# A change to a kernel

A Trainium2 kernel in Tile for eight cores. Each change is traced through the code before it is run; then its result is given, and at the end why.

## The reference

~~~python
import numpy as np
import jax
import jax.numpy as jnp
def _softmax(x, axis=-1):
    return jax.nn.softmax(x, axis=axis)
def _gelu(x):
    return jax.nn.gelu(x, approximate=True)
def _silu(x):
    return jax.nn.silu(x)
def _sigmoid(x):
    return jax.nn.sigmoid(x)
def _layernorm(x, axis=-1, eps=1e-05):
    m = jnp.mean(x, axis=axis, keepdims=True)
    v = jnp.var(x, axis=axis, keepdims=True)
    return (x - m) / jnp.sqrt(v + eps)
def _scatter_add(tgt, idx, src, axis=0):
    return tgt.at[idx].add(src)
def _segment_sum(src, seg, n):
    return jax.ops.segment_sum(src, seg, n)
kernel_name = 'mk_xattn_ffn_d1_seqx_r8_871bef'
def setup_float32(seed: int=0):
    np.random.seed(seed)
    _w = jnp.asarray
    def _rec_inputs():
        import jax
        import jax.numpy as jnp
        _rk = jax.random.key(0)
        x = -0.0002928 + 1 * jax.random.normal(jax.random.fold_in(_rk, 1), (1, 1024, 128), jnp.float32)
        _lenS = 1024 - jax.random.randint(jax.random.fold_in(_rk, 7), (1,), 0, max(1, 1024 // 4) + 1, jnp.int32)
        _lenS2 = 6404 - jax.random.randint(jax.random.fold_in(_rk, 8), (1,), 0, max(1, 6404 // 4) + 1, jnp.int32)
        _ctx_768P = jax.random.normal(jax.random.fold_in(_rk, 11), (1, 16, 96), jnp.float32)
        _ctx_768c = jax.random.dirichlet(jax.random.fold_in(_rk, 511), 0.3 * jnp.ones((16,), jnp.float32), (1, 6404))
        _ctx_768t = jnp.einsum('bsk,bkd->bsd', _ctx_768c, _ctx_768P)
        _ctx_768t = _ctx_768t * jax.lax.rsqrt(jnp.mean(jnp.square(_ctx_768t)) + 1e-12) * 0.953939
        ctx_768 = 2.09791e-05 + 1.00001 * (_ctx_768t + 0.3 * jax.random.normal(jax.random.fold_in(_rk, 611), (1, 6404, 96), jnp.float32))
        return (x, ctx_768)
    x, ctx_768 = _rec_inputs()
    def _L0_xattn_setup():
        import jax, jax.numpy as jnp
        import numpy as np
        H = 8
        D = 64
        SCALE = D ** (-0.5)
        key = jax.random.key(0)
        ks = jax.random.split(key, 7)
        B, Nq, Nkv = (2, 256, 256)
        Cq, Ck, I = (128, 96, H * D)
        return {'x': jax.random.normal(ks[0], (B, Nq, Cq), jnp.float32), 'context': jax.random.normal(ks[1], (B, Nkv, Ck), jnp.float32), 'Wq': jax.random.normal(ks[2], (Cq, I), jnp.float32) * Cq ** (-0.5), 'Wk': jax.random.normal(ks[3], (Ck, I), jnp.float32) * Ck ** (-0.5), 'Wv': jax.random.normal(ks[4], (Ck, I), jnp.float32) * Ck ** (-0.5), 'Wo': jax.random.normal(ks[5], (I, Cq), jnp.float32) * I ** (-0.5), 'bo': jnp.zeros((Cq,), jnp.float32)}
    _L0_xattn_all = _L0_xattn_setup()
    _L0_xattn_in = {k: v for k, v in _L0_xattn_all.items() if k in ('Wq', 'Wk', 'Wv', 'Wo', 'bo')}
    del _L0_xattn_all
    def _L0_ffn_setup():
        import jax, jax.numpy as jnp
        import numpy as np
        from jax import lax
        T, B, I, M, O = (32, 64, 128, 128, 128)
        def _xavier(key, shape):
            fan_out, fan_in = shape
            limit = float(np.sqrt(6.0 / (fan_in + fan_out)))
            return jax.random.uniform(key, shape, jnp.float32, -limit, limit)
        key = jax.random.key(0)
        ks = jax.random.split(key, 9)
        x = jax.random.normal(ks[0], (T, B, I), jnp.float32)
        return {'x': x, 'wf': _xavier(ks[1], (M, I)), 'uf': _xavier(ks[2], (M, M)), 'bf': jnp.zeros((M,), jnp.float32), 'wi': _xavier(ks[3], (M, I)), 'ui': _xavier(ks[4], (M, M)), 'bi': jnp.zeros((M,), jnp.float32), 'wc': _xavier(ks[5], (M, I)), 'uc': _xavier(ks[6], (M, M)), 'bc': jnp.zeros((M,), jnp.float32), 'wo': _xavier(ks[7], (O, I)), 'uo': _xavier(ks[8], (O, M)), 'bo': jnp.zeros((O,), jnp.float32), 'in_c': jnp.zeros((M,), jnp.float32)}
    _L0_ffn_all = _L0_ffn_setup()
    _L0_ffn_in = {k: v for k, v in _L0_ffn_all.items() if k in ('wf', 'uf', 'bf', 'wi', 'ui', 'bi', 'wc', 'uc', 'bc', 'wo', 'uo', 'bo', 'in_c')}
    del _L0_ffn_all
    return {'x': x, 'ctx_768': ctx_768, 'L0_xattn_Wq': _L0_xattn_in['Wq'], 'L0_xattn_Wk': _L0_xattn_in['Wk'], 'L0_xattn_Wv': _L0_xattn_in['Wv'], 'L0_xattn_Wo': _L0_xattn_in['Wo'], 'L0_xattn_bo': _L0_xattn_in['bo'], 'L0_ffn_wf': _L0_ffn_in['wf'], 'L0_ffn_uf': _L0_ffn_in['uf'], 'L0_ffn_bf': _L0_ffn_in['bf'], 'L0_ffn_wi': _L0_ffn_in['wi'], 'L0_ffn_ui': _L0_ffn_in['ui'], 'L0_ffn_bi': _L0_ffn_in['bi'], 'L0_ffn_wc': _L0_ffn_in['wc'], 'L0_ffn_uc': _L0_ffn_in['uc'], 'L0_ffn_bc': _L0_ffn_in['bc'], 'L0_ffn_wo': _L0_ffn_in['wo'], 'L0_ffn_uo': _L0_ffn_in['uo'], 'L0_ffn_bo': _L0_ffn_in['bo'], 'L0_ffn_in_c': _L0_ffn_in['in_c']}
def reference_float32(x, ctx_768, L0_xattn_Wq, L0_xattn_Wk, L0_xattn_Wv, L0_xattn_Wo, L0_xattn_bo, L0_ffn_wf, L0_ffn_uf, L0_ffn_bf, L0_ffn_wi, L0_ffn_ui, L0_ffn_bi, L0_ffn_wc, L0_ffn_uc, L0_ffn_bc, L0_ffn_wo, L0_ffn_uo, L0_ffn_bo, L0_ffn_in_c):
    import jax
    import jax.numpy as jnp
    def _L0_xattn_ref(x, context, Wq, Wk, Wv, Wo, bo):
        import jax, jax.numpy as jnp
        import numpy as np
        H = 8
        D = 64
        SCALE = D ** (-0.5)
        B, Nq, _ = x.shape
        Nkv = context.shape[1]
        q = (x @ Wq).reshape(B, Nq, H, D)
        k = (context @ Wk).reshape(B, Nkv, H, D)
        v = (context @ Wv).reshape(B, Nkv, H, D)
        sim = jnp.einsum('bihd,bjhd->bhij', q, k) * SCALE
        attn = jax.nn.softmax(sim, axis=-1)
        out = jnp.einsum('bhij,bjhd->bihd', attn, v).reshape(B, Nq, H * D)
        return out @ Wo + bo
    def _L0_ffn_ref(x, wf, uf, bf, wi, ui, bi, wc, uc, bc, wo, uo, bo, in_c):
        import jax, jax.numpy as jnp
        import numpy as np
        from jax import lax
        T, B, I, M, O = (32, 64, 128, 128, 128)
        def _xavier(key, shape):
            fan_out, fan_in = shape
            limit = float(np.sqrt(6.0 / (fan_in + fan_out)))
            return jax.random.uniform(key, shape, jnp.float32, -limit, limit)
        batch = x.shape[1]
        c0 = jnp.broadcast_to(in_c, (batch, in_c.shape[0]))
        def step(c, xt):
            ft = jax.nn.sigmoid(xt @ wf.T + c @ uf.T + bf)
            it = jax.nn.sigmoid(xt @ wi.T + c @ ui.T + bi)
            gt = jnp.tanh(xt @ wc.T + c @ uc.T + bc)
            c = ft * c + it * gt
            return (c, None)
        c_final, _ = lax.scan(step, c0, x)
        h = jnp.tanh(jnp.einsum('tbi,oi->tbo', x, wo) + c_final @ uo.T + bo)
        return h
    x = x + _L0_xattn_ref(_layernorm(x, axis=-1), ctx_768, L0_xattn_Wq, L0_xattn_Wk, L0_xattn_Wv, L0_xattn_Wo, L0_xattn_bo)
    x = x + _L0_ffn_ref(_layernorm(x, axis=-1), L0_ffn_wf, L0_ffn_uf, L0_ffn_bf, L0_ffn_wi, L0_ffn_ui, L0_ffn_bi, L0_ffn_wc, L0_ffn_uc, L0_ffn_bc, L0_ffn_wo, L0_ffn_uo, L0_ffn_bo, L0_ffn_in_c)
    return x
_drawn_inputs = setup_float32
def setup_float32(seed=0):
    import zlib
    import numpy as np
    out = dict(_drawn_inputs(seed))
    spreads = {'L0_xattn_bo': (0.0, 0.1),
     'L0_ffn_bf': (0.0, 2.0),
     'L0_ffn_bi': (0.0, 0.8),
     'L0_ffn_bc': (0.0, 0.524),
     'L0_ffn_bo': (0.0, 0.1),
     'L0_ffn_in_c': (0.0, 0.278)}
    factors = {'L0_ffn_wf': 6.303, 'L0_ffn_uf': 22.306, 'L0_ffn_ui': 8.0, 'L0_ffn_uc': 3.558}
    for name, (base, spread) in spreads.items():
        noise = np.random.default_rng([zlib.crc32(name.encode()), seed]).standard_normal(out[name].shape)
        drawn = base * np.exp(spread * noise) if base else spread * noise
        out[name] = jnp.asarray(drawn.astype(out[name].dtype))
    for name, factor in factors.items():
        out[name] = (out[name] * factor).astype(out[name].dtype)
    return out
def setup_inputs():
    return {k: jnp.asarray(v).astype(jnp.bfloat16) for k, v in setup_float32(0).items()}
def reference(**inputs):
    out = reference_float32(**{k: v.astype(jnp.float32) for k, v in inputs.items()})
    return jax.tree.map(lambda v: v.astype(jnp.bfloat16), out)
~~~

## The kernel

This version passes the check below.

~~~python
import concourse.bass as bass
from concourse import mybir
FP = mybir.dt.float32
BF = mybir.dt.bfloat16
ACT = mybir.ActivationFunctionType
ALU = mybir.AluOpType
H, DH, C, CK, NQ = 8, 64, 128, 96, 128
NKV = 6404
NT = 50
NL = NKV - NT * 128
EPS = 1e-5
E1 = 0.03564453125
E2 = 0.003082275390625
L_MIN, L_MAX = 1e-25, 1e30
ALL_GOOD = 0x44800000
PET = 8
def input_shard_spec():
    return {"x": (None, ("core_a", "core_b", "hbm"), None)}
def kernel(tc, ins, outs):
    nc = tc.nc
    out = outs[0]
    ctx = ins["ctx_768"][0]
    E = mybir.EngineType
    with tc.sbuf_pool(name="const", bufs=1) as cp, tc.sbuf_pool(name="work", bufs=1) as wp, \
         tc.sbuf_pool(name="pt", bufs=5) as ptp, \
         tc.manual_schedule(engines={E.PE, E.Activation, E.DVE, E.Pool, E.SP}):
        x_sb = cp.tile([128, C + 2], BF, name="x_sb")
        wq_sb = cp.tile([C, 512], BF, name="wq_sb")
        wk_sb = cp.tile([CK, 512], BF, name="wk_sb")
        wv_sb = cp.tile([CK, 512], BF, name="wv_sb")
        wo_sb = cp.tile([128, 4, C], BF, name="wo_sb")
        ctxv = cp.tile([128, NT, CK + 1], BF, name="ctxv")
        lw = cp.tile([128, 8, 128], BF, name="lw")
        rows = cp.tile([128, 6, 128], BF, name="rows")
        c0b = cp.tile([128, 1], BF, name="c0b")
        lrow = cp.tile([NL, CK], BF, name="lrow")
        ctxl = cp.tile([64, CK + 1], BF, name="ctxl")
        ident = cp.tile([128, 128], BF, name="ident")
        mhalf = cp.tile([128, 1], FP, name="mhalf")
        ones = cp.tile([128, 128], BF, name="ones")
        fill = cp.tile([128, 512], BF, name="fill")
        ctxF = cp.tile([CK, NL + NT * 128], BF, name="ctxF")
        ctxT = ctxF[:, NL:].rearrange("p (t k) -> p t k", k=128)
        lT = ctxF[:, 0:NL]
        ctx_r = ctx[0:NT * 128, :].rearrange("(p t) d -> p t d", t=NT)
        def load_ctx(eng, a, b):
            eng.dma_start(out=ctxv[:, a:b, 0:CK], in_=ctx_r[:, a:b, :])
        nc.sync.dma_start(out=wq_sb[:], in_=ins["L0_xattn_Wq"][:, :])
        nc.scalar.dma_start(out=x_sb[:, 0:C], in_=ins["x"][0])
        nc.sync.dma_start(out=wk_sb[:], in_=ins["L0_xattn_Wk"][:, :])
        nc.scalar.dma_start(out=lrow[:], in_=ctx[NT * 128:NKV, :])
        nc.vector.memset(fill[:], 0.0)
        nc.vector.memset(mhalf[:], -0.5)
        nc.vector.memset(ctxv[:, :, CK:CK + 1], 1.0)
        nc.vector.memset(ones[:], 1.0)
        nc.vector.memset(ctxl[:], 0.0)
        nc.vector.memset(x_sb[:, C:C + 1], E1)
        nc.vector.memset(x_sb[:, C + 1:C + 2], E2)
        nc.gpsimd.memset(ident[:], 0.0)
        nc.gpsimd.affine_select(out=ident[:], in_=ident[:], pattern=[[-1, 128]], compare_op=ALU.not_equal,
                                fill=1.0, base=0, channel_multiplier=1)
        for a, b in [(0, 4), (4, 8)]:
            load_ctx(nc.sync, a, b)
        nc.sync.dma_start(out=wv_sb[:], in_=ins["L0_xattn_Wv"][:, :])
        nc.sync.dma_start(out=wo_sb[:], in_=ins["L0_xattn_Wo"][:, :].rearrange("(b p) c -> p b c", p=128))
        for a, b in [(8, 16), (16, 32), (32, 50)]:
            load_ctx(nc.sync, a, b)
        warm = wp.tile([128, 1], FP, name="warm")
        nc.scalar.activation(out=warm[:], in_=mhalf[:], func=ACT.Exp)
        def ln_stats(src, tag):
            st = wp.tile([128, 6], FP, name="st" + tag)
            mv = wp.tile([128, 2], FP, name="mv" + tag)
            rs = wp.tile([128, 1], FP, name="rs" + tag)
            nc.vector.bn_stats(out=st[:], in_=src)
            nc.vector.bn_aggr(out=mv[:], in_=st[:])
            ve = wp.tile([128, 1], FP, name="ve" + tag)
            nc.vector.tensor_scalar_add(ve[:], mv[:, 1:2], EPS)
            nc.gpsimd.tensor_tensor(out=rs[:], in0=ve[:], in1=mhalf[:], op=ALU.pow)
            return mv, rs
        def ln_apply(dst, src, mv, rs):
            nc.vector.tensor_scalar(out=dst, in0=src, scalar1=mv[:, 0:1], scalar2=rs[:],
                                    op0=ALU.subtract, op1=ALU.mult)
        wqT = [cp.tile([128, 2, C], BF, name="wqT%d" % i) for i in range(2)]
        wkT = cp.tile([128, 4, CK], BF, name="wkT")
        A = [cp.tile([C, 4, CK], BF, name="A%d" % r) for r in range(2)]
        qT = [cp.tile([CK, 512], BF, name="qT%d" % r) for r in range(2)]
        pre = tc.psum_pool(name="pre", bufs=1)
        pp = pre.__enter__()
        pct = [pp.tile([128, 1024], BF, name="pct%d" % i) for i in range(2)]
        pwq = [pp.tile([128, 1024], BF, name="pwq%d" % i) for i in range(2)]
        pxd = pp.tile([128, 512], FP, name="pxd")
        pwk = pp.tile([128, 8, 128], BF, name="pwk")
        pq = [pp.tile([128, 512], FP, name="pq%d" % i) for i in range(2)]
        pa = [pwq[r][:].bitcast(FP) for r in range(2)]
        def spin(n, w=128):
            for _ in range(n):
                nc.tensor.matmul(pxd[:, 0:w], lhsT=fill[:, 0:128], rhs=fill[:, 0:w], start=True, stop=True)
        spin(4, 512)
        spin(1)
        for i in range(2):
            for b in range(2):
                nc.tensor.transpose(pwq[i][:, b * C:(b + 1) * C], wq_sb[:, (2 * i + b) * 128:(2 * i + b + 1) * 128], ident[:])
            nc.scalar.copy(wqT[i][:].rearrange("p b c -> p (b c)"), pwq[i][:, 0:2 * C])
        spin(1)
        for b in range(4):
            nc.tensor.transpose(pwk[:, b, 0:CK], wk_sb[:, b * 128:(b + 1) * 128], ident[0:CK, 0:CK])
        spin(5)
        mv1, rs1 = ln_stats(x_sb[:, 0:C], "1")
        xn = wp.tile([128, C], BF, name="xn")
        xnT = wp.tile([128, 128], BF, name="xnT")
        nc.vector.tensor_scalar_mul(wkT[:], pwk[:, 0:4, 0:CK], DH ** -0.5)
        for b in range(4):
            for r in range(2):
                nc.tensor.matmul(pa[r][:, b * CK:(b + 1) * CK], lhsT=wqT[b // 2][64 * r:64 * r + 64, b % 2, :],
                                 rhs=wkT[64 * r:64 * r + 64, b, :], start=True, stop=True)
        ln_apply(xn[:], x_sb[:, 0:C], mv1, rs1)
        pxn = pq[1][:].bitcast(BF)[:, 0:128]
        nc.tensor.transpose(pxn, xn[:], ident[:])
        nc.scalar.copy(A[0][:].rearrange("p b d -> p (b d)"), pa[0][:, 0:4 * CK])
        nc.vector.tensor_copy(xnT[:], pxn)
        nc.vector.tensor_copy(A[1][:].rearrange("p b d -> p (b d)"), pa[1][:, 0:4 * CK])
        nc.tensor.transpose(pct[1][0:CK, 0:NL], lrow[:], ident[0:NL, 0:NL])
        for t in range(2):
            nc.tensor.transpose(pct[1][0:CK, NL + t * 128:NL + (t + 1) * 128], ctxv[:, t, 0:CK], ident[:])
        nc.scalar.copy(ctxF[:, 0:NL + 256], pct[1][0:CK, 0:NL + 256])
        spin(2)
        for r in range(2):
            for b in range(4):
                nc.tensor.matmul(pq[r][0:CK, b * NQ:(b + 1) * NQ], lhsT=A[r][:, b, :], rhs=xnT[:], start=True, stop=True)
            if r == 0:
                nc.scalar.copy(qT[0][:], pq[0][0:CK, :])
                for t in range(2, PET):
                    nc.tensor.transpose(pct[0][0:CK, (t - 2) * 128:(t - 1) * 128], ctxv[:, t, 0:CK], ident[:])
            else:
                nc.vector.tensor_copy(qT[1][:], pq[1][0:CK, :])
        nc.vector.tensor_copy(ctxT[:, 2:PET, :].rearrange("p t k -> p (t k)"), pct[0][0:CK, 0:128 * (PET - 2)])
        def scores_left(r):
            for j in range(4 * r, 4 * r + 4):
                nc.tensor.matmul(pct[1][:].bitcast(FP)[:, NL * j:NL * j + NL], lhsT=qT[r][:, (j % 4) * NQ:(j % 4 + 1) * NQ],
                                 rhs=lT, start=True, stop=True)
        p0 = [ptp.tile([128, 512], BF, name="p0%d" % r, bufs=1) for r in range(2)]
        plq = ptp.tile([128, 32], BF, name="plq", bufs=1)
        pl = ptp.tile([64, NQ], BF, name="pl", bufs=1)
        for r in range(2):
            nc.tensor.matmul(pq[r][:], lhsT=ctxT[:, 0, :], rhs=qT[r][:], start=True, stop=True)
            nc.scalar.activation(out=p0[r][:], in_=pq[r][:], func=ACT.Exp)
            scores_left(r)
        nc.scalar.activation(out=plq[:], in_=pct[1][:].bitcast(FP)[:, 0:NL * H], func=ACT.Exp)
        pre.__exit__(None, None, None)
        for i, n in enumerate(("wf", "wi", "wc", "wo", "uf", "ui", "uc", "uo")):
            nc.sync.dma_start(out=lw[:, i, :], in_=ins["L0_ffn_" + n][:, :])
        nc.gpsimd.memset(rows[:], 0.0)
        for i, n in enumerate(("L0_ffn_bf", "L0_ffn_bi", "L0_ffn_bc", "L0_ffn_bo", "L0_xattn_bo")):
            nc.sync.dma_start(out=rows[0:1, i, :], in_=ins[n][:].unsqueeze(0))
        nc.sync.dma_start(out=c0b[:], in_=ins["L0_ffn_in_c"][:].unsqueeze(1))
        for g in range(2):
            for j in range(4):
                p0l = 32 * g + 16 * g + NL * j
                nc.sync.dma_start(out=ctxl[p0l:p0l + NL, 0:CK], in_=ctx[NT * 128:NKV, :])
        mask = cp.tile([64, 4], BF, name="mask")
        ctxlv = cp.tile([64, 4, CK + 1], BF, name="ctxlv")
        nc.gpsimd.memset(mask[:], 1.0)
        nc.gpsimd.memset(ctxl[:, CK:CK + 1], 1.0)
        for g in range(2):
            nc.gpsimd.affine_select(out=mask[32 * g:32 * g + 32, :], in_=mask[32 * g:32 * g + 32, :], pattern=[[-NL, 4]],
                                    compare_op=ALU.is_ge, fill=0.0, base=-16 * g, channel_multiplier=1)
            nc.gpsimd.affine_select(out=mask[32 * g:32 * g + 32, :], in_=mask[32 * g:32 * g + 32, :], pattern=[[NL, 4]],
                                    compare_op=ALU.is_ge, fill=0.0, base=NL - 1 + 16 * g, channel_multiplier=-1)
        nc.gpsimd.tensor_tensor(out=ctxlv[:], in0=ctxl[:].unsqueeze(1).to_broadcast([64, 4, CK + 1]),
                                in1=mask[:].unsqueeze(2).to_broadcast([64, 4, CK + 1]), op=ALU.mult)
        wvT = cp.tile([128, 4, CK], BF, name="wvT")
        W = cp.tile([CK, H, C], BF, name="W")
        accx = tc.psum_pool(name="acc", bufs=1, reuse_waits="tile")
        sx = tc.psum_pool(name="ps", bufs=3, reuse_waits="tile")
        accp = accx.__enter__()
        for i in range(2):
            accp.tile([128, 512], FP, name="hold%d" % i, tag="acc%d" % i)
        psp = sx.__enter__()
        def fold_a():
            for i in range(3):
                for j in range(4):
                    nc.vector.transpose(wvT[32 * j:32 * j + 32, :, 32 * i:32 * i + 32],
                                        wv_sb[32 * i:32 * i + 32, :].rearrange("p (b m) -> p b m", b=4)[:, :, 32 * j:32 * j + 32])
        def fold_b():
            pw2 = psp.tile([CK, 2, 4, C], FP, name="pw2", tag="s")
            for b in range(4):
                for r in range(2):
                    nc.tensor.matmul(pw2[:, r, b, :], lhsT=wvT[64 * r:64 * r + 64, b, :],
                                     rhs=wo_sb[64 * r:64 * r + 64, b, :], start=True, stop=True)
            nc.vector.tensor_copy(W[:, 0:4, :], pw2[:, 0])
            nc.vector.tensor_copy(W[:, 4:8, :], pw2[:, 1])
        def scores(t, split=False):
            s = psp.tile([128, H * NQ], FP, name="s", tag="s")
            for r in range(2):
                nc.tensor.matmul(s[:, r * 512:r * 512 + 512], lhsT=ctxT[:, t, :], rhs=qT[r][:], start=True, stop=True)
            if split:
                p2 = [ptp.tile([128, 512], BF, name="p2%d" % r, bufs=1) for r in range(2)]
                for r in range(2):
                    nc.scalar.activation(out=p2[r][:], in_=s[:, r * 512:r * 512 + 512], func=ACT.Exp)
                return lambda j: p2[j // 4][:, (j % 4) * NQ:(j % 4 + 1) * NQ]
            p = ptp.tile([128, H * NQ], BF, name="p", tag="p")
            nc.scalar.activation(out=p[:], in_=s[:], func=ACT.Exp)
            return lambda j: p[:, j * NQ:(j + 1) * NQ]
        acc = []
        def av(t, p, first, last, again=False, half=(0, 1)):
            if first and not again:
                acc.extend(accp.tile([128, 4, CK + 1], FP, name="acc%d" % i, tag="acc%d" % i) for i in range(2))
            if t == NT:
                for g in half:
                    nc.tensor.matmul(acc[g][:], lhsT=p[32 * g:32 * g + 32, :], rhs=ctxlv[32 * g:32 * g + 32],
                                     start=False, stop=False, skip_group_check=True)
                return
            for j in [4 * g + b for g in half for b in range(4)]:
                nc.tensor.matmul(acc[j // 4][:, j % 4, :], lhsT=p(j), rhs=ctxv[:, t, :],
                                 start=(first and j % 4 == 0), stop=last, skip_group_check=True)
        lwT = cp.tile([128, 8, 128], BF, name="lwT")
        c0 = cp.tile([128, 1], FP, name="c0")
        c0B = cp.tile([128, 128], BF, name="c0B")
        def dve_ctx(a, b):
            for i in range(4):
                for j in range(3):
                    nc.vector.transpose(ctxT[32 * j:32 * j + 32, a:b, 32 * i:32 * i + 32],
                                        ctxv[32 * i:32 * i + 32, a:b, 32 * j:32 * j + 32])
        def dve_weights():
            for i in range(4):
                for j in range(4):
                    nc.vector.transpose(lwT[32 * j:32 * j + 32, :, 32 * i:32 * i + 32],
                                        lw[32 * i:32 * i + 32, :, 32 * j:32 * j + 32])
            for a, b in ((0, 2), (4, 6), (7, 8)):
                nc.vector.tensor_scalar_mul(lwT[:, a:b, :], lwT[:, a:b, :], 0.5)
            nc.vector.tensor_scalar_mul(rows[0:1, 0:2, :], rows[0:1, 0:2, :], 0.5)
            nc.vector.tensor_copy(c0[:], c0b[:])
            nc.vector.tensor_copy(c0B[:], c0b[:].to_broadcast([128, 128]))
            nc.vector.tensor_scalar(out=uoc[:], in0=lwT[:, 7, :], scalar1=c0[:], scalar2=None, op0=ALU.mult)
        Wc = cp.tile([CK, H, C], BF, name="Wc")
        uoc = cp.tile([128, 128], BF, name="uoc")
        dmean = cp.tile([128, 128], BF, name="dmean")
        wm = cp.tile([CK, H], FP, name="wm")
        bm = cp.tile([1, 1], FP, name="bm")
        def dve_centre():
            nc.vector.tensor_reduce(out=wm[:], in_=W[:], axis=mybir.AxisListType.X, op=ALU.add)
            nc.vector.scalar_tensor_tensor(out=Wc[:], in0=wm[:].unsqueeze(2).to_broadcast([CK, H, C]), scalar=-1.0 / C, in1=W[:],
                                           op0=ALU.mult, op1=ALU.add)
            nc.vector.tensor_scalar(out=dmean[:], in0=ident[:], scalar1=mv1[:, 0:1], scalar2=-1.0, op0=ALU.mult, op1=ALU.mult)
            nc.vector.tensor_reduce(out=bm[:], in_=rows[0:1, 4, :], axis=mybir.AxisListType.X, op=ALU.add)
            nc.vector.tensor_scalar_mul(bm[:], bm[:], -1.0 / C)
            nc.vector.tensor_scalar(out=rows[0:1, 5, :], in0=rows[0:1, 4, :], scalar1=bm[0:1, :], scalar2=None, op0=ALU.add)
        def left_keys():
            for i in range(4):
                for g in range(2):
                    nc.vector.transpose(pl[32 * g:32 * g + 32, 32 * i:32 * i + 32], plq[32 * i:32 * i + 32, :])
        order = list(range(NT))
        LA = 3
        ps = {0: lambda j: p0[j // 4][:, (j % 4) * NQ:(j % 4 + 1) * NQ]}
        jobs = {0: lambda: dve_ctx(8, 11), 1: lambda: (left_keys(), dve_ctx(11, 14)), 2: lambda: dve_ctx(14, 20),
                3: lambda: dve_ctx(20, 26), 13: fold_a, 14: lambda: dve_ctx(26, 32), 22: fold_b,
                23: lambda: dve_ctx(32, 38), 24: lambda: dve_ctx(38, 44), 25: lambda: dve_ctx(44, 50), 26: dve_weights, 27: dve_centre}
        N = len(order)
        for k in range(N):
            if k > 0:
                ps[k] = scores(order[k], split=(k == N - 1))
            if k in jobs:
                jobs[k]()
            if k == 1:
                av(0, ps[0], True, False, half=(0,))
            elif k == LA:
                av(0, ps.pop(0), True, False, True, half=(1,))
            elif k > LA:
                av(order[k - LA], ps.pop(k - LA), False, False)
            if k == 24:
                av(NT, pl, False, False)
        y = wp.tile([128, C], BF, name="y")
        res = wp.tile([128, C], FP, name="res")
        ht = wp.tile([128, C], FP, name="ht")
        ok = wp.tile([128, H], BF, name="ok")
        good = wp.tile([1, 1], FP, name="good")
        def finish(ta, tag, fast):
            pr = ta[:, 0, 0:C + 2]
            pg = ta[:, 1, 0:384].rearrange("p (i q) -> p i q", i=3)
            tb = psp.tile([128, 2, 512], FP, name="tb" + tag, tag="s")
            tcc = psp.tile([128, 2, 512], FP, name="tcc" + tag, tag="s")
            pg1 = tcc[:, 1, 0:128]
            pu = tb[:, 1, 0:C]
            pok = tcc[0:1, 1, 128:128 + H]
            po = [tb[:, 0, 0:128].bitcast(BF), None, tcc[:, 0, 0:128].bitcast(BF), None]
            rec8 = wp.tile([128, H], FP, name="rec8" + tag)
            rec = [rec8[:, 0:4], rec8[:, 4:8]]
            oh = [wp.tile([128, 2, CK], BF, name="oh%d" % i + tag) for i in range(4)]
            ohT = [wp.tile([CK, 2, 128], BF, name="ohT%d" % i + tag) for i in range(4)]
            def norm(i):
                j = (2 * i) % 4
                nc.vector.tensor_tensor(out=oh[i][:], in0=acc[i // 2][:, j:j + 2, 0:CK],
                                        in1=rec[i // 2][:, j:j + 2].unsqueeze(2).to_broadcast([128, 2, CK]), op=ALU.mult)
            def flip(i):
                for b in range(2):
                    nc.tensor.transpose(po[i][0:CK, b * 128:(b + 1) * 128], oh[i][:, b, :], ident[:])
            def proj(i, dst, w, last=False):
                for b in range(2):
                    nc.tensor.matmul(dst, lhsT=ohT[i][:, b, :], rhs=w[:, 2 * i + b, :], start=False, stop=(last and b == 1))
            prc = pr[:, 0:C]
            nc.tensor.matmul(pr, lhsT=ident[:], rhs=x_sb[:], start=True, stop=False)
            nc.tensor.matmul(prc, lhsT=dmean[:], rhs=ones[:], start=False, stop=False)
            nc.tensor.matmul(prc, lhsT=ones[:], rhs=rows[:, 5, :], start=False, stop=False)
            nc.vector.reciprocal(rec[0], acc[0][:, :, CK])
            norm(0)
            for b in range(2):
                nc.scalar.activation(out=oh[1][:, b, :], in_=acc[0][:, 2 + b, 0:CK], func=ACT.Copy, scale=rec8[:, 2 + b:3 + b])
            nc.vector.reciprocal(rec[1], acc[1][:, :, CK])
            norm(2)
            norm(3)
            td = accp.tile([128, 512], FP, name="td" + tag, tag="acc0")
            dm = accp.tile([128, 512], FP, name="dm" + tag, tag="acc1")
            po[1], po[3] = td[:, 0:128].bitcast(BF), dm[:, 0:128].bitcast(BF)
            def stir(n, w=384):
                for _ in range(n if fast else 0):
                    nc.tensor.matmul(dm[:, 128:128 + w], lhsT=fill[:, 0:128], rhs=fill[:, 0:w], start=True, stop=True)
            flip(0)
            for i in range(3):
                nc.tensor.matmul(pg[:, i, :], lhsT=lwT[:, 4 + i, :], rhs=c0B[:], start=(i == 0), stop=False,
                                 skip_group_check=True)
                nc.tensor.matmul(pg[:, i, :], lhsT=rows[:, i, :], rhs=ones[:], start=False, stop=False,
                                 skip_group_check=True)
            flip(2)
            flip(1)
            flip(3)
            nc.scalar.copy(ohT[0][:].rearrange("p b q -> p (b q)"), po[0][0:CK, 0:256])
            nc.vector.tensor_copy(ohT[2][:].rearrange("p b q -> p (b q)"), po[2][0:CK, 0:256])
            nc.scalar.copy(ohT[1][:].rearrange("p b q -> p (b q)"), po[1][0:CK, 0:256])
            nc.vector.tensor_copy(ohT[3][:].rearrange("p b q -> p (b q)"), po[3][0:CK, 0:256])
            if fast:
                nc.vector.tensor_scalar(out=ok[:], in0=rec8[:], scalar1=1.0 / L_MAX, scalar2=None, op0=ALU.is_ge)
                nc.vector.scalar_tensor_tensor(out=ok[:], in0=rec8[:], scalar=1.0 / L_MIN, in1=ok[:], op0=ALU.is_le, op1=ALU.mult)
            for i in (0, 2, 1, 3):
                proj(i, prc, Wc, i == 3)
            sq = wp.tile([128, C + 2], BF, name="sq" + tag)
            ms = wp.tile([128, 1], FP, name="ms" + tag)
            rs2 = wp.tile([128, 1], FP, name="rs2" + tag)
            xc = wp.tile([128, C], BF, name="xc" + tag)
            x2n = wp.tile([128, C], BF, name="x2n" + tag)
            nc.scalar.activation(out=sq[:], in_=pr, func=ACT.Square, scale=C ** -0.5, accum_out=ms[:])
            if fast:
                nc.gpsimd.tensor_tensor(out=rs2[:], in0=ms[:], in1=mhalf[:], op=ALU.pow)
            else:
                nc.scalar.sqrt(rs2[:], ms[:])
                nc.vector.reciprocal(rs2[:], rs2[:])
            nc.vector.tensor_copy(xc[:], prc)
            nc.tensor.matmul(pu, lhsT=ident[:], rhs=x_sb[:, 0:C], start=True, stop=False)
            nc.tensor.matmul(pu, lhsT=ones[:], rhs=rows[:, 4, :], start=False, stop=False)
            for i in range(4):
                proj(i, pu, W, i == 3)
            nc.tensor.matmul(pg1, lhsT=ones[:], rhs=rows[:, 3, :], start=True, stop=False)
            nc.tensor.matmul(pg1, lhsT=c0B[:], rhs=lwT[:, 7, :], start=False, stop=False)
            if fast:
                nc.tensor.matmul(pok, lhsT=ones[:, 0:1], rhs=ok[:], start=False, stop=True, skip_group_check=True)
            stir(2)
            nc.scalar.copy(res[:], pu)
            nc.vector.tensor_scalar(out=x2n[:], in0=xc[:], scalar1=rs2[:], scalar2=None, op0=ALU.mult)
            if fast:
                nc.vector.tensor_reduce(out=good[:], in_=pok, axis=mybir.AxisListType.X, op=ALU.add)
            p6 = td[:, 128:192].bitcast(BF)
            nc.tensor.transpose(p6, x2n[:], ident[:])
            x2T = wp.tile([128, 128], BF, name="x2T" + tag)
            nc.vector.tensor_copy(x2T[:], p6)
            stir(1, 256)
            for i in (1, 2, 0):
                nc.tensor.matmul(pg[:, i, :], lhsT=lwT[:, i, :], rhs=x2T[:], start=False, stop=True, skip_group_check=True)
            nc.tensor.matmul(pg1, lhsT=x2T[:], rhs=lwT[:, 3, :], start=False, stop=False)
            stir(2)
            gf = wp.tile([128, 128], BF, name="gf" + tag)
            gi = wp.tile([128, 2, 128], FP, name="gi" + tag)
            ig = wp.tile([128, 128], BF, name="ig" + tag)
            nc.scalar.activation(out=gi[:], in_=pg[:, 1:3, :], func=ACT.Tanh)
            nc.scalar.activation(out=gf[:], in_=pg[:, 0, :], func=ACT.Tanh)
            nc.vector.scalar_tensor_tensor(out=ig[:], in0=gi[:, 0, :], scalar=1.0, in1=gi[:, 1, :], op0=ALU.add, op1=ALU.mult)
            nc.tensor.matmul(pg1, lhsT=gf[:], rhs=uoc[:], start=False, stop=False)
            nc.tensor.matmul(pg1, lhsT=ig[:], rhs=lwT[:, 7, :], start=False, stop=True)
            nc.scalar.activation(out=ht[:], in_=pg1, func=ACT.Tanh)
        ta = psp.tile([128, 2, 512], FP, name="ta", tag="s")
        for g in range(2):
            for k in range(N - LA, N):
                av(order[k], ps[k], False, k == N - 1, half=(g,))
        finish(ta, "", True)
        n_good = nc.values_load(good[:].bitcast(mybir.dt.int32), engines=(E.PE, E.Activation, E.DVE), min_val=0, max_val=ALL_GOOD)
        with tc.If(n_good < ALL_GOOD):
            GT = 8
            groups = [(a, min(a + GT, NT)) for a in range(0, NT, GT)]
            mx = wp.tile([128, H, len(groups)], FP, name="mx")
            mneg = wp.tile([128, H], FP, name="mneg")
            mhi = wp.tile([128, H], BF, name="mhi")
            mhf = wp.tile([128, H], FP, name="mhf")
            mlo = wp.tile([128, H], FP, name="mlo")
            dneg = [[wp.tile([128, 4, NQ], BF, name="dneg%d%d" % (i, r)) for r in range(2)] for i in range(2)]
            for j in range(H):
                qj = qT[j // 4][:, (j % 4) * NQ:(j % 4 + 1) * NQ]
                for g, (a, b) in enumerate(groups):
                    s = psp.tile([128, GT * 128], FP, name="sm", tag="s")
                    n = (b - a) * 128
                    for u in range(a, b, 4):
                        v = min(u + 4, b)
                        nc.tensor.matmul(s[:, (u - a) * 128:(v - a) * 128], lhsT=qj,
                                         rhs=ctxT[:, u:v, :].rearrange("p t k -> p (t k)"), start=True, stop=True)
                    if b == NT:
                        nc.tensor.matmul(s[:, n:n + NL], lhsT=qj, rhs=lT, start=True, stop=True)
                        n += NL
                    nc.vector.tensor_reduce(out=mx[:, j, g:g + 1], in_=s[:, 0:n], axis=mybir.AxisListType.X, op=ALU.max)
            nc.vector.tensor_reduce(out=mneg[:], in_=mx[:], axis=mybir.AxisListType.X, op=ALU.max)
            nc.vector.tensor_scalar_mul(mneg[:], mneg[:], -1.0)
            nc.vector.tensor_copy(mhi[:], mneg[:])
            nc.vector.tensor_copy(mhf[:], mhi[:])
            nc.vector.tensor_sub(mlo[:], mneg[:], mhf[:])
            for j in range(H):
                for i, m in enumerate((mhf, mlo)):
                    nc.vector.tensor_scalar(out=dneg[i][j // 4][:, j % 4, :], in0=ident[:], scalar1=m[:, j:j + 1], scalar2=None,
                                            op0=ALU.mult)
            acc[:] = [accp.tile([128, 4, CK + 1], FP, name="bcc%d" % i, tag="acc%d" % i) for i in range(2)]
            for k, t in enumerate(list(range(45)) + [NT] + list(range(45, NT))):
                s = psp.tile([128, H * NQ], FP, name="sx", tag="s")
                if t == NT:
                    plqx = ptp.tile([128, 32], BF, name="plqx", bufs=1)
                    plx = ptp.tile([64, NQ], BF, name="plx", bufs=1)
                    for j in range(H):
                        nc.tensor.matmul(s[:, NL * j:NL * j + NL], lhsT=qT[j // 4][:, (j % 4) * NQ:(j % 4 + 1) * NQ], rhs=lT,
                                         start=True, stop=True)
                    for j in range(H):
                        nc.scalar.activation(out=plqx[:, NL * j:NL * j + NL], in_=s[:, NL * j:NL * j + NL], func=ACT.Exp,
                                             bias=mneg[:, j:j + 1])
                    for i in range(4):
                        for g in range(2):
                            nc.vector.transpose(plx[32 * g:32 * g + 32, 32 * i:32 * i + 32], plqx[32 * i:32 * i + 32, :])
                    av(t, plx, False, False)
                    continue
                for r in range(2):
                    sr = s[:, r * 512:r * 512 + 512]
                    nc.tensor.matmul(sr, lhsT=ctxT[:, t, :], rhs=qT[r][:], start=True, stop=False)
                    for i in range(2):
                        nc.tensor.matmul(sr, lhsT=ones[:], rhs=dneg[i][r][:].rearrange("p j q -> p (j q)"), start=False, stop=(i == 1))
                p = ptp.tile([128, H * NQ], BF, name="px", tag="p")
                nc.scalar.activation(out=p[:], in_=s[:], func=ACT.Exp)
                av(t, lambda j: p[:, j * NQ:(j + 1) * NQ], k == 0, k == N, True)
            tax = psp.tile([128, 2, 512], FP, name="tax", tag="s")
            finish(tax, "x", False)
        nc.vector.tensor_add(y[:], ht[:], res[:])
        sx.__exit__(None, None, None)
        accx.__exit__(None, None, None)
        every = wp.tile([128, 8, C], BF, name="every")
        with tc.collective(replica_groups=[list(range(8))], shared_outs=[every[:]], sems=1) as cc:
            (recv,) = cc.sems
            cc.remote_dma_broadcast_einops(every[:], y[:], remote_sem=recv, repeat="R (a j) f -> S (R a) j f", sizes={"j": 8})
            cc.wait_inc(recv, 16, acquire=[every[:]])
        nc.sync.dma_start(out=out[0].rearrange("(p j) f -> p j f", j=8), in_=every[:])
~~~

## The check

Each version is built for the chip and then run in the instruction-level simulator with its race detector on. The run must end, and the outputs must be finite and agree with the reference within bounds. A version can fail by a data race, a semaphore race, a deadlock, NaN or inf, wrong values, a read of memory that it has not written, or a refusal by the build. The simulator fills memory that was never written with NaN and refuses most reads of bytes that still belong to an earlier tile. Tile gives a tile its slot at its first write; tiles of one tag take their slots in the order in which the code first writes them, while other ready work may be reordered; a deadlock over slots is found when the kernel is built. The race detector takes semaphore waits and drains, with what follows from them, as order. Queue order serves between TensorE's matmuls and transposes, except in the row-tile case below; on another engine it does not order a compute instruction's write after an earlier compute instruction's read, whatever the distance. It also counts as data races, when nothing orders them, two engines on one PSUM bank and 32-partition quadrant, reads included; two matmuls from different row tiles of one tiling mode into one bank and quadrant; and two Pool instructions in which different Q7 cores both read or both write the same 16 partitions, the cores being counted from each operand's start partition. A wait on an engine's compute instruction covers its earlier compute instructions. Most reads of SBUF or PSUM bytes last written under another tensor's name are refused, padding included.

## Change 1, to the kernel above

~~~diff
--- before.py
+++ after.py
@@ -1,5 +1,7 @@
 import concourse.bass as bass
 from concourse import mybir
+from concourse.libnrt import PhysicalAddress
+from concourse.replica_groups import get_dma_mask_from_physical, logical_to_physical_core_id
 FP = mybir.dt.float32
 BF = mybir.dt.bfloat16
 ACT = mybir.ActivationFunctionType
@@ -442,9 +444,17 @@
         nc.vector.tensor_add(y[:], ht[:], res[:])
         sx.__exit__(None, None, None)
         accx.__exit__(None, None, None)
-        every = wp.tile([128, 8, C], BF, name="every")
-        with tc.collective(replica_groups=[list(range(8))], shared_outs=[every[:]], sems=1) as cc:
+        gath = nc.dram_tensor("gath", [8, NQ * C], BF)
+        with tc.collective(replica_groups=[list(range(8))], shared_outs=[gath[:, :]], sems=1) as cc:
             (recv,) = cc.sems
-            cc.remote_dma_broadcast_einops(every[:], y[:], remote_sem=recv, repeat="R (a j) f -> S (R a) j f", sizes={"j": 8})
-            cc.wait_inc(recv, 16, acquire=[every[:]])
-        nc.sync.dma_start(out=out[0].rearrange("(p j) f -> p j f", j=8), in_=every[:])
+            for arm in tc.SwitchCoreId([E.Pool], n=256):
+                first = arm.logical - arm.logical % 8
+                phys = [logical_to_physical_core_id(first + r, arm.node_id_4) for r in range(8)]
+                masks = [get_dma_mask_from_physical(p, phys[0]) for p in phys]
+                root = PhysicalAddress.from_phys(phys[0])
+                r = arm.logical % 8
+                cc.remote_dma(gath[r, :].rearrange("(p f) -> p f", p=NQ), y[:], remote_sem=recv, pid=root.pnc, routing_id=root.rid,
+                              dma_engine_mask=masks[r])
+                if r == 0:
+                    cc.wait_inc(recv, sum(m.bit_count() for m in masks), acquire=[gath[:, :]])
+        nc.sync.dma_start(out=out[0].rearrange("(r q) f -> r (q f)", r=8), in_=gath[:, :])
~~~

### Trace

1. Inventory of the diff.
 - Imports: `PhysicalAddress`, `get_dma_mask_from_physical`, `logical_to_physical_core_id`. No memory is touched.
 - `every`, an SBUF tile [128, 8, 128] BF, goes. `gath`, a DRAM tensor [8, 16384] BF, comes and is the new `shared_outs`.
 - The broadcast from every core to all eight is replaced by one `cc.remote_dma` per core, in a `SwitchCoreId` arm on Pool, from `y` into `gath[r, :]` at `root`.
 - `cc.wait_inc(recv, 16, ...)` becomes a wait for the sum of the mask bit counts, in the arm with `r == 0` only.
 - The last `nc.sync.dma_start` reads `gath` instead of `every`, with a new rearrangement of `out`. It stands outside the switch.

2. Shapes. `NQ * C` is 128 * 128 = 16384. `gath[r, :].rearrange("(p f) -> p f", p=NQ)` is [128, 128], the shape of `y`, and both sides are BF, so no cast occurs. The final DMA views `out[0]`, [1024, 128], as [8, 16384], which equals `gath`. Each row is 32 KiB and contiguous. Each operand of a copy is SBUF or DRAM, with no PSUM involved.

3. Does the new layout put rows where the old one put them? The old pattern places row 8a + j of rank R at partition 16R + a, column block j, and the output map sends that to row 8(16R + a) + j = 128R + 8a + j. The new code puts row p of rank r at element p * 128 of row r, and then at output row 128r + p. For r = 0, p = 0 both give 0; for r = 3, p = 17 both give 401; for r = 7, p = 127 both give 1023. The order is preserved.

4. Does the switch choose consistent ranks? At logical 0, `first` is 0 and r is 0. At logical 5, `first` is 0 and r is 5. At logical 255, `first` is 248 and r is 7. All eight arms of a group compute the same `phys` list and the same `root`. The destination is the root's memory in each case, because `pid=root.pnc` and `routing_id=root.rid` come from `phys[0]`.

5. Is `y` ready? It is written by `nc.vector.tensor_add(y[:], ht[:], res[:])` and read on Pool's queue by the remote DMA. That is a tracked read after write on a tile, with a semaphore supplied by the dataflow. `y` has its own allocation in `wp` and is not rewritten later. No reuse hazard follows.

6. Does the count agree with the old 16? The passing code waits for 16 with eight senders, hence 2 per sender. The new wait is `sum(m.bit_count() for m in masks)`, with sender r using `masks[r]`, so it is 16 again if each mask has two bits. The Trainium skill's DMA page says each participating engine's last descriptor makes a strongly ordered +1 write, but it also says that software generation posts from all 16 engines. How `remote_dma` applies `dma_engine_mask` lies in the helper, which is not printed. By construction sender and receiver use the same masks, including `masks[0]` for the root's own copy. No mismatch is shown.

7. Can the root's wait be met while one row is missing? The threshold is the sum of all eight contributions, each sent once, and `recv` has one use. Reaching the sum needs every contribution. No increment is met by a second wait, and none is cleared in the printed code.

8. Can the root deadlock? Its own remote DMA is issued before the wait in its arm, and the other cores wait for nothing from it inside theirs beyond the collective's readiness. Arms 1 to 7 have no wait on `recv`. No cycle appears.

9. Is the root's final read ordered? `acquire=[gath[:, :]]` sits on Pool's wait, and the SP DMA reads `gath` after it. The DRAM tensor is the acquired operand, so the read has a producer to wait on. On the root, all 8 rows are present before the copy.

10. What do the other seven cores read? The final line is unconditional: `nc.sync.dma_start(out=..., in_=gath[:, :])`. Consider core 1. Its arm sends `y` to row 1 of the root's `gath`, not to its own. No core addresses core 1's `gath`, because each `pid` is `root.pnc`. No local write to it exists either: no memset, no DMA, and no broadcast from the root back. Core 4 and core 7 are the same, with r = 4 and r = 7.

11. Could the allocation be one shared buffer, so that core 1 reads the root's rows? `nc.dram_tensor("gath", ...)` is an ordinary tensor of each core's program, and a physical destination had to be given to reach the root's copy. Even were it shared, arms 1 to 7 have no wait on `recv`, so their copy could start before the rows land. Neither reading supplies ordered data to those cores. In the old code each core received `every` and waited for 16, so each wrote a complete `out`.

12. What follows from the read? Memory never written holds NaN in the simulator. A DMA from DRAM to DRAM does no arithmetic, so the NaN goes straight to `out` on cores 1 to 7. There is no output shard specification that limits the result to core 0, while the old code wrote a full copy on each core. Whether the check inspects only the root's `out` is not in the printed lines; that is the one way for this to be harmless.

13. Other places. Removing `every` frees SBUF. No crossbar DMA transpose exists in the kernel, so the skill's warning about transposes beside remote writes does not apply. `nc.vector.transpose` and `nc.tensor.transpose` are engine instructions.

14. Weighing. Layout, rank choice, the root's count and the root's read close. The remaining fault is on seven cores on every schedule: `gath` is copied to `out` though nothing wrote it there. The forecast is NaN in the outputs of those cores, with an unwritten-read refusal as the neighbouring form of the same fault, and a pass only if core 0's output alone is judged.

Verdict before the run: it produces NaN or inf (chance of passing: 36 in 100).

### Result

The version produced NaN or inf.

~~~text
concourse.bass_interp.WorkerFailure: Worker process crashed during simulation: 2 (exit code 1), 3 (exit code 1), 4 (exit code 1), 5 (exit code 1), 6 (exit code 1), 8 (exit code 1)
Worker 2 raised bass_rust.NonfiniteError: gath has 131072 nan elements, 100%
(The other workers' errors are in this exception's `raised`, and on stderr.)
~~~

## Trying a fix

Step 10 found this: only the root's `gath` is filled. The message's 131072 nan elements, 100%, are all 8 * 16384 elements of worker 2's `gath`. As every core copies `gath` to `out`, every core has to receive all eight rows and declare their count.

~~~diff
--- before.py
+++ after.py
@@ -451,10 +451,10 @@
                 first = arm.logical - arm.logical % 8
                 phys = [logical_to_physical_core_id(first + r, arm.node_id_4) for r in range(8)]
-                masks = [get_dma_mask_from_physical(p, phys[0]) for p in phys]
-                root = PhysicalAddress.from_phys(phys[0])
                 r = arm.logical % 8
-                cc.remote_dma(gath[r, :].rearrange("(p f) -> p f", p=NQ), y[:], remote_sem=recv, pid=root.pnc, routing_id=root.rid,
-                              dma_engine_mask=masks[r])
-                if r == 0:
-                    cc.wait_inc(recv, sum(m.bit_count() for m in masks), acquire=[gath[:, :]])
+                for p in phys:
+                    peer = PhysicalAddress.from_phys(p)
+                    cc.remote_dma(gath[r, :].rearrange("(p f) -> p f", p=NQ), y[:], remote_sem=recv, pid=peer.pnc, routing_id=peer.rid,
+                                  dma_engine_mask=get_dma_mask_from_physical(phys[r], p))
+                masks = [get_dma_mask_from_physical(p, phys[r]) for p in phys]
+                cc.wait_inc(recv, sum(m.bit_count() for m in masks), acquire=[gath[:, :]])
         nc.sync.dma_start(out=out[0].rearrange("(r q) f -> r (q f)", r=8), in_=gath[:, :])
~~~

Each core now sends row r to all eight copies of `gath`, and each declares the sum over its eight senders, so the final read is filled and ordered everywhere. Both ends compute a mask from the same source and destination pair. The new risks are eight remote sends per arm, 2048 over 256 arms, and whether the helper accepts these masks and counts for destinations other than the root. These are smaller than the risk of leaving seven outputs unwritten. Chance of passing: 77 in 100.

The patched version passed the check.

The run confirms that sends to all eight cores, with an announced count in every arm, satisfy the check; the patched version was not run on a chip. The patch cures the fault: every local `gath` gets its eight rows before the copy. It gives up the gather to one root, with eight sends per core instead of one. "every core has to receive" holds only if every core's `out` must be right; a copy confined to the root was not tried.

## Why change 1 failed

The rule is the check's own: memory never written holds NaN, and a `dma_start` that reads it as BF, as the last line does, fails the run. A count does not supply data: only the arms with `r == 0` announced one, and the join pads the other arms, so their copy was released though nothing had come. Before the change, the broadcast wrote `every` on all eight cores. On a chip the other cores would copy leftover HBM bytes into their outputs.

The trace in hindsight. The forecast was right. Step 10 decided it.

Step 9 is false in "`acquire=[gath[:, :]]` sits on Pool's wait": by default `cc.wait_inc` executes nothing and holds no engine. The later SP read of the acquired `gath` itself waits for the count. Step 8's "issued before the wait in its arm" treats it as an executed wait too, though its conclusion stands.

Step 6 left two bits per mask as an if; how `remote_dma` turns a mask into increments lies in the unprinted helper, and the patched version passes with the same form of sum, taken per destination. Step 12 left open whether only the root's `out` is judged. The patched version fills every `out`, so its pass does not settle that. The message names `gath`, not `out`, so step 12's "the NaN goes straight to `out`" is not what stopped the run, and judging core 0's output alone, which steps 12 and 14 took as enough for a pass, would not have made the read harmless. The 100% does not by itself close step 11's idea of one shared buffer, since a read before any row landed would look the same; that `gath` is an ordinary tensor of each core's program is what speaks against it.

To carry over. When a broadcast to all cores becomes sends to one root, check every later unconditional read of the receive buffer on the other cores, and ask who writes their local copy.
